# A change to a kernel

A Trainium2 kernel in raw Bass. Each change is traced through the code before it is run; then its result is given, and at the end why.

## The inputs

From the reference program:

~~~python
kernel_name = 'mk_flamingo_gated_d2_seqx_r4_fb84e5'
~~~

The reference program's inputs, by name, type and shape:

~~~text
x: float32 [16, 100, 512]
ctx_512: float32 [16, 361, 128]
g_xattn: float32 [2]
g_ffn: float32 [2]
L0_xattn_Wq: float32 [2048, 512]
L0_xattn_w_kc_q: float32 [16, 128, 384]
L0_xattn_w_kc_kv: float32 [16, 128, 128]
L0_xattn_W_qr: float32 [16, 384, 64]
L0_xattn_W_kr: float32 [16, 128, 64]
L0_xattn_Wo: float32 [512, 2048]
L0_ffn_w_gate: float32 [2048, 512]
L0_ffn_w_up: float32 [2048, 512]
L0_ffn_w_down: float32 [512, 2048]
L1_xattn_Wq: float32 [512, 512]
L1_xattn_Wkv_expand: float32 [1024, 128]
L1_xattn_Wout: float32 [512, 512]
L1_ffn_Wr: float32 [512, 7]
L1_ffn_br: float32 [7]
L1_ffn_gate_bias: float32 [7]
L1_ffn_Wup: float32 [7, 512, 512]
L1_ffn_bup: float32 [7, 512]
L1_ffn_Wgate: float32 [7, 512, 512]
L1_ffn_bgate: float32 [7, 512]
L1_ffn_Wdown: float32 [7, 512, 512]
L1_ffn_bdown: float32 [7, 512]
L1_ffn_Wsu: float32 [512, 512]
L1_ffn_bsu: float32 [512]
L1_ffn_Wsg: float32 [512, 512]
L1_ffn_bsg: float32 [512]
L1_ffn_Wsd: float32 [512, 512]
L1_ffn_bsd: float32 [512]
~~~

## The kernel

This version passes the check below. Parts that the changes do not touch are left out, as marked.

~~~python
from contextlib import ExitStack
import concourse.bass as bass
from concourse import mybir
from concourse.alu_op_type import AluOpType as ALU
F32 = mybir.dt.float32
F32R = mybir.dt.float32r
BF16 = mybir.dt.bfloat16
I32 = mybir.dt.int32
ACT = mybir.ActivationFunctionType
AX = mybir.AxisListType
B, S, D = 16, 100, 512
L, DC = 361, 128
LE = L + L % 2
KC = D // 128
EPS = 1e-5
H0, DK, CQ, R = 16, 128, 384, 64
PAIRS = H0 // 2
CB = CQ // 128
LC, LCN = 121, 3
# ... lines 20 to 43 left out
        self.mv, self.rstd, self.nmr, self.stats, self.std = (
            a[0:S] for a in (self.mv_all, self.rstd_all, self.nmr_all, self.stats_all, self.std_all))
# ... lines 46 to 49 left out
        self.ps = ctx.enter_context(nc.psum_tensor("banks", [128, 8, 512], F32))
# ... lines 51 to 63 left out
class NormSems:
    def __init__(self, core, tag):
# ... lines 66 to 68 left out
        self.rstd = core.sem(tag + "_rstd")
# ... lines 70 to 76 left out
def norm_rstd_dve(dve, core, std, rstd, tiles, earlier=0, all_rows=False):
    lo, hi = tiles.start, tiles.stop
    dve.wait_ge(std, earlier + 1)
    rows = slice(0, 128 if all_rows else S)
# ... lines 81 to 91 left out
    for k, step in enumerate(steps):
        step().then_inc(rstd, 1)
        dve.wait_ge(rstd, earlier * len(steps) + k + 1)
def norm_stats_act(act, core, s, tiles):
    act.wait_ge(s.var, len(tiles))
    act.activation(core.std[:, tiles.start:tiles.stop], core.mv[:, tiles.start:tiles.stop, 1],
                   ACT.Sqrt, bias=core.eps[0:S, 0:1]).then_inc(s.std, 1)
def latent_attention(core, x_in, x_rows, ctx_in, g_x, g_f, w_pack, rope_q, rope_k, w_ffn, w_quant):
    nc, ps = core.nc, core.ps
    tag = "la_"
    RUNS = 2 * PAIRS
    with ExitStack() as own:
        def sb(name, shape, dt=F32):
            return core.sbuf(tag + name, shape, dt, own)
# ... lines 106 to 136 left out
        RUN = 2 * CB * NT
        XN_AT = 4 * (HT - CUTS[1])
# ... lines 139 to 142 left out
        xn = [flat[0:S, i * RUN + XN_AT:i * RUN + XN_AT + D] for i in range(2)]
# ... lines 144 to 149 left out
        normed, x_t, x_high, x_low = sem("normed"), sem("x_transposed"), sem("x_high"), sem("x_low")
# ... lines 151 to 213 left out
        def tokens_of(n, run):
            cut = CUTS[n // PAIRS]
            return (cut, HT) if run else (0, cut)
        def ctx_of(n, run, low):
            lo, hi = tokens_of(n, run)
            each = 2 * (hi - lo)
            return ctx_all[:, run, low * each:(low + 1) * each].rearrange("p (h s) -> p h s", h=2)
# ... lines 221 to 226 left out
        def mixed(n, b):
            return n * PIECES + b + 1 + (b >= CUTS[n // PAIRS] // S)
        def mixed_bank():
            return ps[:, V_BANK, 0:2 * S].rearrange("p (h s) -> p h s", h=2)
        def delta(n, run, k):
            lo, hi = (v + n // PAIRS * HT for v in tokens_of(n, run))
# ... lines 233 to 241 left out
        def tile_of(n):
            return n - PAIRS if 0 <= n - PAIRS < TILES0 else None
        def tile_bank(t):
            return TILE_BANKS[0 if t < TILES0 else (t - TILES0) % len(TILE_BANKS)]
        def tile_rows(t):
            if t < TILES0:
                return core.x_all[:, PT + t % 3, :]
            return wts[0][0:rows_of_tile(t), (t - TILES0) * D:(t - TILES0 + 1) * D]
# ... lines 250 to 263 left out
        with nc.Block() as block:
            @block.sync
            def _(sp):
# ... lines 267 to 296 left out
                            load_chunk(c + 2)
                def load_tile(t):
                    sp.dma_start(tile_rows(t), x_rows[t * 128:(t + 1) * 128, :]).then_inc(f_in[t % 3], 16)
# ... lines 300 to 306 stand in the diff
                    if PAIRS + 3 <= n < PAIRS + TILES0:
                        sp.wait_ge(f_add, n - PAIRS - 2)
                        load_tile(n - PAIRS)
                    if n == RUNS:
                        sp.wait_ge(k_psum, (n - 1) * UNITS)
                        full = B * S // 128
                        sp.dma_start(wts[0][:, 0:(full - TILES0) * D].rearrange("p (t d) -> p t d", d=D),
# ... lines 314 to 318 left out
                    sp.wait_ge(k_psum, (n - 1) * UNITS)
                    if ends_half(n - 2):
                        sp.dma_start(raw_all, ctx_in[1]).then_inc(kv_loaded, 16)
                        sp.wait_ge(kv_roped, 2 * HB)
                    sp.dma_start(wts[n % 2][:], w_pack[n % PAIRS]).then_inc(w_in[n % 2], 16)
                    if n == PAIRS + 1:
                        load_chunk(0)
                        load_chunk(1)
                    refill_signs(n - 1, slice(0, 3))
                sp.wait_ge(q_out, 16 * len(chunks))
            @block.gpsimd
            def _(pool):
# ... lines 331 to 349 left out
                def rotate(half, batches):
# ... lines 351 to 355 left out
                    for b in batches:
# ... lines 357 to 365 left out
                        if half:
                            pool.wait_ge(v_psum, (PAIRS - 1) * HB + b + 1)
# ... lines 368 to 399 left out
            def _(pe):
                def turn_x(t):
# ... lines 402 to 404 left out
                    elif t >= HB:
                        pe.wait_ge(k_low, PAIRS * UNITS)
                    for k in range(KC):
                        mm = pe.transpose(ps[:, B_BANKS[t % 2], k * S:(k + 1) * S], xn[t % 2][:, k * 128:(k + 1) * 128],
                                          core.ident[0:S, 0:S])
                    mm.then_inc(x_t, 1)
                def turn_kv(n, b):
# ... lines 412 to 420 left out
                    for c in range(LCN):
                        rows = min(LC, L - c * LC)
# ... lines 423 to 425 left out
                def project(n, u, blocks=range(KC)):
# ... lines 427 to 431 left out
                    if starts_half(n) and h == 0 and 0 in blocks:
                        pe.wait_ge(x_low, n // PAIRS * HB + GB * (run + 1))
# ... lines 434 to 441 left out
                def widen(n, u, c):
# ... lines 443 to 447 left out
                    elif starts_half(n):
                        pe.wait_ge(x_low, n // PAIRS * HB + HB)
# ... lines 450 to 513 left out
                def out(n, run, k):
                    first, count = tokens_of(n, run)[0], tokens_of(n, run)[1] - tokens_of(n, run)[0]
                    if run == 0 and k == 0:
                        pe.wait_ge(v_low, n * PIECES + CUTS[n // PAIRS] // S + 1)
# ... lines 518 to 538 left out
                def turn_tile(t):
                    n = rows_of_tile(t)
                    if t < TILES0:
                        pe.wait_ge(o_add, PAIRS * OUTS)
                        pe.wait_ge(k_low, (PAIRS + t) * UNITS + 3)
# ... lines 544 to 561 left out
                def pair(n):
# ... lines 563 to 594 left out
                    if starts_half(n):
                        turn_kv(n, 6)
                        turn_kv(n, 7)
                        pe.wait_ge(kv_low, n // PAIRS * HB + HB)
# ... lines 599 to 651 left out
            def _(act):
                def norm(t):
                    if t % HB >= 2:
                        act.wait_ge(x_t, t - 1)
                    act.activation(xn[t % 2], core.x[:, t, :], ACT.Identity, bias=core.nmr[:, t:t + 1],
                                   scale=core.rstd[:, t:t + 1]).then_inc(normed, 1)
                def x_split(t):
                    act.wait_ge(x_t, t + 1)
                    act.copy(xth[:, :, t % HB * S:(t % HB + 1) * S], bank_rows(B_BANKS[t % 2])).then_inc(x_high, 1)
                def kv_split(n, b):
                    act.wait_ge(kv_t, n // PAIRS * HB + b + 1)
                    act.copy(kvh[:, b, 0:L], ps[:, KV_BANKS[b % 2], 0:L]).then_inc(kv_high, 1)
                def high(n, u):
                    act.wait_ge(a_psum, n * UNITS + u + 1)
                    if u >= 2:
                        act.wait_ge(b_psum, (n * UNITS + u - 1) * CB)
                    elif early(n):
                        act.wait_ge(b_psum, ((n - 1) * UNITS + u + 3) * CB)
                    act.copy(qh[:, u % 2, :], ps[:, unit_bank(n, u), 0:NT]).then_inc(a_high, 1)
# ... lines 671 to 682 left out
                def std(part):
                    ts = slice(PARTS[part].start, PARTS[part].stop)
                    act.wait_ge(x_var, PARTS[part].stop)
                    act.activation(core.std[:, ts], core.mv[:, ts, 1], ACT.Sqrt,
                                   bias=core.eps[0:S, 0:1]).then_inc(x_std, 1)
# ... lines 688 to 701 left out
                def pair(n):
# ... lines 703 to 729 left out
                    for s in slots(n):
                        if s < ITEMS:
# ... lines 732 to 734 left out
                            act.activation(prob[:, s % 4, 0:L], ps[0:S, s % 2, 0:L], ACT.Exp,
                                           bias=nmax[:, s % 4:s % 4 + 1],
# ... lines 737 to 802 left out
            def _(dve):
# ... lines 804 to 814 left out
                def kv_split(n, b):
                    dve.wait_ge(kv_high, n // PAIRS * HB + b + 1)
                    dve.tensor_tensor(kvl[:, b, 0:L], ps[:, KV_BANKS[b % 2], 0:L], kvh[:, b, 0:L].bitcast(F32),
                                      ALU.subtract).then_inc(kv_low, 1)
                def low(n, u):
                    dve.wait_ge(a_high, n * UNITS + u + 1)
                    dve.tensor_tensor(ql[:, u % 2, :], ps[:, unit_bank(n, u), 0:NT], qh[:, u % 2, :].bitcast(F32),
                                      ALU.subtract).then_inc(a_low, 1)
                def rope(n, u, c):
# ... lines 824 to 829 left out
                    if starts_half(n) and k == 0:
                        dve.wait_ge(x_t, n // PAIRS * HB + HB)
# ... lines 832 to 1019 left out
FIRST = 4
def rows_of_tile(t):
    return min(128, B * S - t * 128)
def quantised_ffn(core, w_quant, x_next, shared, w_att, ctx_in):
    nc, ps = core.nc, core.ps
    tag = "qf_"
    GATE, UP, DOWN = range(3)
    with ExitStack() as own:
        def sb(name, shape, dt=F32):
            return core.sbuf(tag + name, shape, dt, own)
# ... lines 1030 to 1041 left out
        XB = 3
        xn, xq = sb("xn", [128, XB, D]), sb("xn_quant", [128, 2, D], BF16)
# ... lines 1044 to 1048 left out
        consts, var, std, rstd = sem("consts"), sem("mean_var"), sem("std"), sem("rstd")
# ... lines 1050 to 1052 left out
        x_t, x_done, scales = sem("x_transposed"), sem("x_t_out"), sem("scales")
# ... lines 1054 to 1067 left out
        with nc.Block() as block:
            @block.sync
            def _(sp):
                sp.dma_start(wq[:, GATE, :], w_quant[GATE]).then_inc(loaded[GATE], 16)
                sp.dma_start(wq[:, UP, :], w_quant[UP]).then_inc(loaded[UP], 16)
                sp.dma_start(wq[:, DOWN, :], w_quant[DOWN]).then_inc(loaded[DOWN], 16)
# ... lines 1074 to 1081 left out
            def _(pool):
                pool.memset(rnd[:], ROUND).then_inc(consts, 1)
                pool.tensor_copy(identb[:], core.ident[:]).then_inc(consts, 1)
                def norm(t):
                    n = rows_of_tile(t)
                    pool.wait_ge(rstd, 6 if t < core.packed[1][0] else 12)
# ... lines 1088 to 1101 left out
            def _(pe):
                def turn_x(t):
                    n = rows_of_tile(t)
                    pe.wait_ge(n_q, t + 1)
                    if t >= FIRST:
                        if t >= FIRST + 1:
                            pe.wait_ge(o_add, t - FIRST)
# ... lines 1109 to 1113 left out
                    mm.then_inc(x_t, 1)
# ... lines 1115 to 1140 left out
                def narrow(t):
                    n = rows_of_tile(t)
                    if t == 0:
                        pe.wait_ge(loaded[DOWN], 16)
                    if t >= 2:
                        pe.wait_ge(o_add, t - 1)
                    pe.wait_ge(x_done, min(PT, t + FIRST))
# ... lines 1148 to 1167 left out
            def _(act):
                def root(lo, hi, earlier):
                    if earlier:
                        act.wait_ge(var, earlier)
                    act.activation(core.std_all[:, lo:hi], core.mv_all[:, lo:hi, 1], ACT.Sqrt,
                                   bias=core.eps[:, 0:1]).then_inc(std, 1)
                def x_turned(t):
                    act.wait_ge(x_t, t + 1)
# ... lines 1176 to 1206 left out
                x_turned(FIRST - 1)
                for t in range(PT):
# ... lines 1209 to 1211 left out
                    if t:
                        turn(t - 1)
                        if t + FIRST - 1 < PT:
                            x_turned(t + FIRST - 1)
# ... lines 1216 to 1219 left out
            def _(dve):
                def x_scales(t):
# ... lines 1222 to 1224 left out
                    dve.tensor_reduce(xmax[0:n, k], xn[0:n, t % XB, :], AX.X, ALU.max,
# ... lines 1226 to 1231 left out
                    dve.tensor_scalar(gscale[0:n, k], xscale[0:n, k], core.wscale[0:n, GATE:GATE + 1], None,
                                      ALU.mult).then_inc(scales, 1)
                    dve.tensor_scalar(uscale[0:n, k], xscale[0:n, k], core.wscale[0:n, UP:UP + 1], None,
                                      ALU.mult).then_inc(scales, 1)
                def x_quantise(t):
                    n = rows_of_tile(t)
                    dve.wait_ge(n_mul, t + 1)
                    if t >= 2:
                        dve.wait_ge(x_t, t - 1)
                    dve.tensor_scalar(xq[0:n, t % 2, :], xn[0:n, t % XB, :], ROUND, 127.0,
                                      ALU.subtract, ALU.min).then_inc(n_q, 1)
# ... lines 1243 to 1284 left out
                norm_rstd_dve(dve, core, std, rstd, range(lo), 0, True)
                dve.tensor_scalar(dscale[:], core.wscale[:, DOWN:DOWN + 1], core.gates[:, 2:3], None,
                                  ALU.mult).then_inc(n_bn, 1)
                for t in range(FIRST):
# ... lines 1289 to 1300 stand in the diff
                    dve.bn_aggr(core.mv_all[0:n, t, :], core.stats_all[0:n, t, :]).then_inc(var, 1)
                norm_rstd_dve(dve, core, std, rstd, range(lo, PT), 1, True)
                for t in range(PT):
                    dve.wait_ge(scales, 2 * t + 2)
                    for c in range(NC):
                        widen(t, c)
                        if c == 0 and FIRST <= t + FIRST - 1 < PT:
                            if t:
                                x_quantise(t + FIRST - 1)
                        if c == 1:
                            for g, steps in enumerate(((7, 8), (11, 12))):
                                if t - 1 in steps:
                                    batch_stats(g, steps.index(t - 1))
                    h_scales(t)
                    if t + FIRST < PT:
                        x_scales(t + FIRST)
# ... lines 1317 to 1323 left out
HD = D // H1
HPB = 128 // HD
A_Q, A_O, A_K, A_V = 0, KC * D, 2 * KC * D, 2 * KC * D + D
A_ALL = A_V + D
# ... lines 1328 to 1331 left out
class AttentionWeights:
    def __init__(self, core, ctx):
        self.all = core.sbuf("ca_weights", [128, A_ALL], F32, ctx, "right")[:]
        self.qh, self.ql, self.oh, self.ol = (core.sbuf("ca_" + n, [128, KC, D], F32R, ctx, "right")[:] for n in (
# ... lines 1336 to 1338 left out
        self.high = core.sem("ca_weights_high")
# ... lines 1340 to 1342 left out
    def split(self, pool, zero):
        pool.wait_ge(self.loaded, 16)
        for i, (high, low, at) in enumerate(((self.qh, self.ql, A_Q), (self.oh, self.ol, A_O))):
            hv, lv = (a.rearrange("p k d -> p (k d)") for a in (high, low))
            raw = self.all[:, at:at + KC * D]
            pool.tensor_tensor(hv, raw, zero[:, 0:1].to_broadcast([128, KC * D]), ALU.add).then_inc(self.high, 1)
            pool.wait_ge(self.high, i + 1)
            pool.tensor_tensor(lv, raw, hv.bitcast(F32), ALU.subtract)
        pool.wait_ge(self.lat_loaded, 16)
def causal_attention(core, wa, x_next):
    nc, ps = core.nc, core.ps
    tag = "ca_"
    with ExitStack() as own:
        def sb(name, shape, dt=F32):
            return core.sbuf(tag + name, shape, dt, own)
# ... lines 1358 to 1360 left out
        xn = sb("xn", [S, 2, D])
# ... lines 1362 to 1365 left out
        v = sb("values", [S, VR, D])
# ... lines 1367 to 1374 left out
        var, std, rstd = sem("mean_var"), sem("std"), sem("rstd")
        normed, x_t, x_high, x_low = sem("normed"), sem("x_transposed"), sem("x_high"), sem("x_low")
# ... lines 1377 to 1408 left out
        with nc.Block() as block:
# ... lines 1410 to 1414 left out
            def _(pool):
# ... lines 1416 to 1428 left out
                pool.wait_ge(rstd, 6)
                def norm(t):
                    if t >= 2:
                        pool.wait_ge(x_t, t - 1)
                    if t >= LATE:
                        pool.wait_ge(rstd, 12)
                    pool.tensor_scalar(xn[:, t % 2, :], core.x[:, t, :], core.rstd[:, t:t + 1],
                                       core.nmr[:, t:t + 1], ALU.mult, ALU.add).then_inc(normed, 1)
# ... lines 1437 to 1452 left out
            def _(pe):
                def front(g, k, n):
# ... lines 1455 to 1459 left out
                    if kind == "x":
# ... lines 1461 to 1465 left out
                        mm.then_inc(x_t, 1)
# ... lines 1467 to 1545 left out
            def _(act):
                def front(g, k, n):
                    kind, i = FRONT[k]
                    bank = front_bank(n)
                    if kind == "x":
                        t = g * GB + i
                        act.wait_ge(x_t, t + 1)
# ... lines 1553 to 1585 left out
                def high(b):
                    act.wait_ge(m_psum, b + 1)
                    if b >= 2:
                        act.wait_ge(o_psum, b - 1)
                    act.activation(oh[:, b % 2].rearrange("p c s -> p (c s)"), ps[:, M_BANK, 0:KC * S], ACT.Copy,
                                   scale=core.gates[:, 1:2]).then_inc(m_high, 1)
                def root(lo, hi):
                    act.wait_ge(var, hi)
                    act.activation(core.std[:, lo:hi], core.mv[:, lo:hi, 1], ACT.Sqrt,
                                   bias=core.eps[0:S, 0:1]).then_inc(std, 1)
# ... lines 1596 to 1616 left out
            def _(dve):
# ... lines 1618 to 1645 left out
                def low(b):
                    dve.wait_ge(m_high, b + 1)
                    dve.scalar_tensor_tensor(out=ol[:, b % 2].rearrange("p c s -> p (c s)"),
                                             in0=ps[:, M_BANK, 0:KC * S], scalar=core.gates[:, 1:2],
                                             in1=oh[:, b % 2].rearrange("p c s -> p (c s)").bitcast(F32),
                                             op0=ALU.mult, op1=ALU.subtract).then_inc(m_low, 1)
# ... lines 1652 to 1664 left out
                norm_rstd_dve(dve, core, std, rstd, range(LATE))
                for k in range(NF):
                    front(0, k, k)
                for s in range(SLOTS):
# ... lines 1669 to 1678 left out
                    if s == LATE_AT + GB + 1:
                        norm_rstd_dve(dve, core, std, rstd, range(LATE, B), 1)
# ... lines 1681 to 1685 left out
                    if s >= MIX_AT and (s - MIX_AT) % KC == 0 and (s - MIX_AT) // KC < B:
                        low((s - MIX_AT) // KC)
# ... lines 1688 to 1694 left out
EA = E + 1
MATS = 3
UP, GATE, DOWN = range(MATS)
# ... lines 1698 to 1700 left out
ROWS = N_TOK + BT
SH_TILES = -(-N_TOK // BT)
SH = -(-SH_TILES // 2)
RT = E + (2 * N_TOK - E) // BT
NP = (RT - E) // 2
NS = RT - 2 * NP
RB = NP + NS
# ... lines 1708 to 1714 stand in the diff
        order += [("pair", k)] * (k < NP) + [("single", k)] * (k < NS)
    return order
ROUTED = routed_order()
def is_pair(j):
    return j < SH_TILES // 2 or (j >= SH and ROUTED[j - SH][0] == "pair")
def tiles_of(j):
    return 2 if is_pair(j) else 1
def first_tile(j):
    return sum(tiles_of(i) for i in range(j))
# ... lines 1724 to 1726 left out
def place_of(j):
    kind, k = ROUTED[j - SH]
    return k if kind == "pair" else NP + k
def table_tile(j, i):
    kind, k = ROUTED[j - SH]
# ... lines 1732 to 1736 left out
def version_of(j):
    return 0 if j < SH else pairs_before(j) - pairs_before(SH) + 1
def first_block(v):
    return next(j for j in range(SH, BLOCKS) if is_pair(j) and version_of(j) == v)
# ... lines 1741 to 1744 left out
def expert_ffn(core, w_exp, b_exp, b_down, w_router, b_router, order, tokens, out):
    nc, ps = core.nc, core.ps
    tag = "ex_"
    rows = nc.dram_tensor("normed_rows", (ROWS, D), F32).ap()
    table = nc.dram_tensor("slot_table", (BT * RT, 2), I32).ap()
    with ExitStack() as own:
        def sb(name, shape, dt=F32):
            return core.sbuf(tag + name, shape, dt, own)
        def sem(name):
# ... lines 1754 to 1760 stand in the diff
        gh, gl = sb("g_high", [128, KC, BN], F32R), sb("g_low", [128, KC, BN], F32R)
        sg, gm = sb("silu_gate", [128, 2, BN]), sb("g", [128, KC, BN])
        old_x = core.x_all[:].rearrange("p b d -> p (b d)")
        raw_s = old_x[:, 0:MATS * KC * D].rearrange("p (m w) -> p m w", m=MATS)
        xs, us, gs = (old_x[:, at:at + KC * BT].rearrange("p (k n) -> p k n", k=KC)
                      for at in range(MATS * KC * D, MATS * KC * D + 3 * KC * BT, KC * BT))
        y = sb("block_out", [128, YS, D])
        zero = sb("zero_rows", [128, D])
# ... lines 1769 to 1772 left out
        bias, bsel = sb("biases", [128, EA, 2 * KC]), sb("block_biases", [128, RB + 1, 2 * KC])
        bd, bdr = sb("bias_down", [PGW, D]), sb("bias_down_parts", [PGW, D], F32R)
# ... lines 1775 to 1784 left out
        before, ones = sb("before", [S, S]), sb("ones", [S, 128])
# ... lines 1786 to 1790 left out
        shift, index = sb("shift", [128, 1]), sb("index", [128, RB])
# ... lines 1792 to 1806 left out
        x_t, x_out = sem("x_transposed"), [sem("x_t_out_even"), sem("x_t_out_odd")]
        x_routed, lt_out, lg_done = sem("x_routed"), sem("logits_t_out"), sem("logits_done")
        rows_out = [sem(f"rows_out{k}") for k in range(XR)]
# ... lines 1810 to 1822 left out
        y_added = [sem(f"y_added{k}") for k in range(YS)]
        def width(j):
            return BT * tiles_of(j)
        def new_weights(j):
            return SH <= j < BLOCKS and is_pair(j)
# ... lines 1828 to 1835 left out
        def bias_of(j, m, c):
            v = place_of(j) + 1 if j >= SH else 0
            return bsel[:, v, m * KC + c:m * KC + c + 1]
        def scale_of(j, i):
            if j < SH:
                return core.gates[:, 3:4]
            return tab[:, table_tile(j, i), 1:2].bitcast(F32)
        def rows_in(j):
# ... lines 1844 to 1849 stand in the diff
            if tile >= YS:
# ... lines 1851 to 1857 stand in the diff
        with nc.Block() as block:
# ... lines 1859 to 1864 stand in the diff
                    last = min(B - 1, (BN * j + BT * n - 1) // S)
                    for k in range(min(XR, last + 1)):
                        sp.wait_ge(rows_out[k], 16 * len(range(k, last + 1, XR)))
# ... lines 1868 to 1871 left out
                    sp.dma_start(xg[:, j % 2, 0:n, :],
                                 rows[BN * j:BN * j + BT * n, :].rearrange("(i p) d -> p i d", i=n)
                                 ).then_inc(xg_in[j % 2], 16)
                for dst, src in ((wr[:], w_router), (bias[:], b_exp),
# ... lines 1876 to 1878 left out
                    sp.dma_start(dst, src).then_inc(small_in, 16)
                sp.wait_ge(bias_zero, 1)
                for k in range(3):
# ... lines 1882 to 1888 stand in the diff
                        rows_of(0)
                    if t == 8:
                        rows_of(1)
                sp.wait_ge(consts, 2)
                sp.dma_start(rows[N_TOK:ROWS, :], zero[:]).then_inc(rows_pad, 16)
# ... lines 1894 to 1906 left out
                for j in range(SH, BLOCKS):
                    k = place_of(j)
                    e = sp.value_load(owner_i[0:1, k:k + 1], min_val=0, max_val=E - 1)
                    for m in range(MATS):
                        if is_pair(j):
                            sp.wait_ge(w_low[m], version_of(j))
                            dst, arrived = raw[:, m, :], w_in[m]
                        else:
                            i = single_before(j)
                            if m == UP:
                                sp.wait_ge(u_psum, (i + 1) * KC)
                            elif m == GATE:
# ... lines 1919 to 1923 left out
                    if j == SH:
# ... lines 1925 to 1929 left out
            def _(act):
                def high(v, m):
                    act.wait_ge(w_in[m], (v + 1) * 16)
                    if v:
                        i = pair_before(first_block(v))
                        if m == UP:
                            act.wait_ge(u_psum, (i + 1) * KC)
                        elif m == GATE:
                            act.wait_ge(g_psum, (i + 1) * KC)
                        else:
                            act.wait_ge(d_psum, first_tile(i + 1))
                    act.copy(wh[:, m, :], raw[:, m, :]).then_inc(w_high[m], 1)
                def row_norm(t):
# ... lines 1943 to 1949 stand in the diff
                    act.wait_ge(x_t, t + 1)
                    if g >= 2:
                        act.wait_ge(x_routed, g - 1)
# ... lines 1953 to 1963 left out
                def up_high(j):
                    n = width(j)
                    act.wait_ge(bias_ready, 1 if j < SH else 2)
                    for c in range(KC):
                        act.wait_ge(u_psum, j * KC + c + 1)
                        dst = uh if is_pair(j) else us
                        act.activation(dst[:, c, :], upb(j, c, n), ACT.Identity, bias=bias_of(j, UP, c)).then_inc(u_high, 1)
                        if c == 1 and new_weights(j):
                            high(version_of(j), GATE)
                def gate(j):
                    n = width(j)
                    for c in range(KC + 1):
                        if c < KC:
# ... lines 1977 to 1979 left out
                            act.activation(sg[:, c % 2, 0:n], gateb(c, n), ACT.Silu, bias=bias_of(j, GATE, c)).then_inc(g_silu, 1)
# ... lines 1981 to 1988 left out
                def first_out(j):
# ... lines 1990 to 1992 left out
                    act.activation(y[:, tile % YS, :], ps[:, 4, :], ACT.Copy, scale=scale_of(j, 0)).then_inc(y_act, 1)
                norm_stats_act(act, core, ns, range(B))
                act.wait_ge(ns.rstd, 6)
                row_norm(1)
                row_norm(3)
                for t in range(0, B, 2):
                    if t + 5 < B:
                        row_norm(t + 5)
# ... lines 2001 to 2011 stand in the diff
                for j in range(BLOCKS):
                    gate(j)
                    if j == 0:
# ... lines 2015 to 2019 left out
                    if new_weights(j + 2):
                        high(version_of(j + 2), UP)
                    if j == SH:
                        act.wait_ge(tab_in, 16)
                    first_out(j)
                    if new_weights(j + 1):
                        high(version_of(j + 1), DOWN)
# ... lines 2027 to 2029 left out
            def _(dve):
# ... lines 2031 to 2035 left out
                def low(v, m):
                    dve.wait_ge(w_high[m], v + 1)
                    dve.tensor_tensor(wl[:, m, :], raw[:, m, :], wh[:, m, :].bitcast(F32),
                                      ALU.subtract).then_inc(w_low[m], 1)
# ... lines 2040 to 2047 left out
                def up_low(j):
# ... lines 2049 to 2051 left out
                    for c in range(KC):
                        dve.wait_ge(u_high, j * KC + c + 1)
                        dve.scalar_tensor_tensor(out=ul[:, c, 0:n], in0=upb(j, c, n), scalar=bias_of(j, UP, c),
                                                 in1=uh[:, c, 0:n].bitcast(F32), op0=ALU.add,
                                                 op1=ALU.subtract).then_inc(u_low, 1)
                        if c == 1 and new_weights(j):
                            low(version_of(j), GATE)
                        if j - 1 in BIAS_AT:
                            add_bias(8 * BIAS_AT.index(j - 1) + KC + c)
                def gate(j):
                    n = width(j)
                    for c in range(KC):
# ... lines 2064 to 2070 left out
                        dve.scalar_tensor_tensor(out=gm[:, c, 0:n], in0=upb(j, c, n), scalar=bias_of(j, UP, c),
                                                 in1=sg[:, c % 2, 0:n], op0=ALU.add, op1=ALU.mult).then_inc(g_mul, 1)
                        if j in BIAS_AT:
                            add_bias(8 * BIAS_AT.index(j) + c)
# ... lines 2075 to 2078 left out
                def second_out(j):
# ... lines 2080 to 2082 left out
                    dve.tensor_scalar(y[:, tile % YS, :], ps[:, 5, :], scale_of(j, 1), None, ALU.mult).then_inc(y_dve, 1)
# ... lines 2084 to 2173 left out
                def own():
                    blocks_e = [128, RB, E]
                    at, last = seq[:, E + NP:E + RB], odd_end[:, E - 1:E]
                    step(dve.tensor_copy(index[:, 0:NP], seq[:, E:E + NP]))
                    step(dve.tensor_scalar(index[:, NP:RB], at, last, None, ALU.subtract))
                    step(dve.tensor_scalar(index[:, NP:RB], index[:, NP:RB], 0.5, -0.25, ALU.mult, ALU.add))
                    step(dve.tensor_scalar(index[:, NP:RB], index[:, NP:RB], ROUND, None, ALU.add))
                    step(dve.tensor_scalar(index[:, NP:RB], index[:, NP:RB], ROUND - NP, None, ALU.subtract))
                    step(dve.tensor_tensor(past[:], pair_end[:].unsqueeze(1).to_broadcast(blocks_e),
                                           index[:].unsqueeze(2).to_broadcast(blocks_e), ALU.is_le))
# ... lines 2184 to 2198 left out
                def choose_biases():
                    blocks_e = [128, RB, E]
                    for k in range(2 * KC):
                        step(dve.tensor_tensor(past[:], mine[:], bias[:, 0:E, k].unsqueeze(1).to_broadcast(blocks_e), ALU.mult))
# ... lines 2203 to 2207 left out
                def turned(t):
                    g = t // GB
                    dve.wait_ge(x_t, t + 1)
# ... lines 2211 to 2213 left out
                                    ps[:, t % 4, 0:KC * S].rearrange("p (k s) -> p k s", k=KC)).then_inc(x_out[1], 1)
                for t in range(B):
                    dve.bn_aggr(core.mv[:, t, :], core.stats[:, t, :]).then_inc(ns.var, 1)
# ... lines 2217 to 2224 stand in the diff
                dve.tensor_copy(bdr[:], bd[:]).then_inc(bias_split, 1)
                dve.wait_ge(bias_split, 1)
# ... lines 2227 to 2235 stand in the diff
                    if j == SH:
                        dve.wait_ge(tab_in, 16)
                    gate(j)
                    if j + 1 == SH:
# ... lines 2240 to 2242 left out
                    if new_weights(j + 2):
                        low(version_of(j + 2), UP)
# ... lines 2245 to 2249 left out
                    if tiles_of(j) == 2:
                        second_out(j)
                    if new_weights(j + 1):
                        low(version_of(j + 1), DOWN)
# ... lines 2254 to 2256 left out
            def _(pool):
# ... lines 2258 to 2262 left out
                pool.memset(tab[:, :, 1:2].bitcast(F32), 0.0).then_inc(consts, 1)
                pool.wait_ge(ns.rstd, 6)
                for t in range(0, B, 2):
# ... lines 2266 to 2272 stand in the diff
                pool.memset(ones[:], 1.0).then_inc(consts, 1)
                pool.memset(before[:], 1.0).then_inc(tri_one, 1)
                pool.wait_ge(tri_one, 2)
# ... lines 2276 to 2280 left out
                def gather(j):
                    pool.wait_ge(t_psum, j - 1)
                    for i in range(tiles_of(j)):
                        at = table_tile(j, i)
                        pool.indirect_dma_start(out=xg[:, j % 2, i, :], out_offset=None, in_=rows,
                                                in_offset=bass.IndirectOffsetOnAxis(ap=tab[:, at, 0:1], axis=0)
                                                ).then_inc(xr_in[j % 2], 16)
                def add(tile):
# ... lines 2289 to 2292 left out
                        pool.wait_ge(y_act, j + 1)
                    if j < SH:
# ... lines 2295 to 2301 stand in the diff
                                            compute_op=ALU.add).then_inc(y_added[tile % YS], 16)
                def file(k):
# ... lines 2304 to 2307 left out
                for j in range(BLOCKS):
# ... lines 2309 to 2315 left out
                    adds = list(range(added, min(added + (4 if j < SH + 1 else 2), ready))) if j >= ADD_FROM else []
                    added += len(adds)
                    if j == SH + 1:
                        for k in range(SH_TILES - YS, SH_TILES):
                            pool.wait_ge(y_added[k % YS], slot_uses(k))
                    for c in range(KC):
                        if j > SH + 1:
# ... lines 2323 to 2330 left out
                        if j in FILE_AT:
                            n = 2 * B // len(FILE_AT) // KC
                            for k in range(n):
                                file((FILE_AT.index(j) * KC + c) * n + k)
                    if SH <= j + 3 < BLOCKS:
                        if j + 3 == SH:
# ... lines 2337 to 2340 left out
                for k in range(TILES - YS, TILES):
                    pool.wait_ge(y_added[k % YS], slot_uses(k))
            @block.tensor
            def _(pe):
                passes = ((0, 0), (0, 1), (1, 0))
                def turn(j):
# ... lines 2347 to 2353 left out
                    if j - 2 in BIAS_AT:
                        pe.wait_ge(b_add, 8 * BIAS_AT.index(j - 2) + 8)
                    for i in range(tiles_of(j)):
# ... lines 2357 to 2360 left out
                def up(j):
                    n, pair = width(j), is_pair(j)
                    if pair:
                        pe.wait_ge(xb_low, pairs_before(j) + 1)
                        pe.wait_ge(w_low[UP], version_of(j) + 1)
                    else:
                        pe.wait_ge(xb_high, j + 1)
                        pe.wait_ge(s_in[UP], 16 * (singles_before(j) + 1))
                    for c in range(KC):
# ... lines 2370 to 2376 left out
                        for k in range(KC):
                            if not pair:
                                mm = pe.matmul(upb(j, c, n), mat(raw_s, UP)[:, k, cs], xs[:, k, :],
                                               start=(k == 0), stop=(k == KC - 1))
                                continue
                            for i, (a, x) in enumerate(passes):
                                mm = pe.matmul(upb(j, c, n), mat((wh, wl)[a], UP)[:, k, cs],
# ... lines 2384 to 2386 left out
                        if j - 1 in BIAS_AT:
                            down_bias(8 * BIAS_AT.index(j - 1) + KC + c)
                def gate(j):
                    n, pair = width(j), is_pair(j)
                    if pair:
                        pe.wait_ge(w_low[GATE], version_of(j) + 1)
                    else:
                        pe.wait_ge(s_in[GATE], 16 * (singles_before(j) + 1))
                    for c in range(KC):
                        if c >= 2:
                            pe.wait_ge(g_silu, j * KC + c - 1)
                        elif j and c < tiles_of(j - 1):
# ... lines 2399 to 2402 left out
                        for k in range(KC):
                            if not pair:
                                if c == 0:
                                    pe.wait_ge(u_high, j * KC + k + 1)
                                mm = pe.matmul(gateb(c, n), mat(raw_s, GATE)[:, k, cs], us[:, k, :],
# ... lines 2408 to 2411 left out
                            for i, (a, x) in enumerate(passes):
                                mm = pe.matmul(gateb(c, n), mat((wh, wl)[a], GATE)[:, k, cs], (uh, ul)[x][:, k, :],
                                               start=(k == 0 and i == 0), stop=(k == KC - 1 and i == 2))
                        mm.then_inc(g_psum, 1)
                        if j in BIAS_AT:
                            down_bias(8 * BIAS_AT.index(j) + c)
                def down(j):
                    pair = is_pair(j)
                    if pair:
                        pe.wait_ge(w_low[DOWN], version_of(j) + 1)
                    else:
                        pe.wait_ge(s_in[DOWN], 16 * (singles_before(j) + 1))
                    pe.wait_ge(g_silu, (j + 1) * KC)
                    for t in range(tiles_of(j)):
                        for k in range(KC):
                            if not pair:
                                pe.wait_ge(g_mul, j * KC + k + 1)
                                mm = pe.matmul(ps[:, 4, :], gs[:, k, :], mat(raw_s, DOWN)[:, k, :],
# ... lines 2430 to 2433 left out
                            for i, (a, x) in enumerate(passes):
                                mm = pe.matmul(ps[:, 4 + t, :], (gh, gl)[x][:, k, t * BT:(t + 1) * BT],
                                               mat((wh, wl)[a], DOWN)[:, k, :],
# ... lines 2437 to 2456 left out
                    pe.matmul(ps[0:S, 2 + t % 2, :], pgt[:, t, :], bdr[:], start=True, stop=True).then_inc(b_psum, 1)
                def turn_x(t):
                    pe.wait_ge(normed[t % 2], t // 2 + 1)
# ... lines 2460 to 2466 stand in the diff
                    for k in range(2):
                        pe.wait_ge(x_out[k], 2 * (g + 1))
                    if g >= 2:
# ... lines 2470 to 2514 left out
def build(nc, x, x_rows, ctx_rows, latents, g_xattn, g_ffn, w_pack, rope_q, rope_k, w_ffn, w_att,
          w_exp, b_exp, b_down, w_router, b_router, order, tokens, out):
    with ExitStack() as ctx:
        core = Core(nc, ctx)
        w_quant = nc.dram_tensor("ffn_signs", (3, 128, KC * DI), BF16).ap()
        x_next = nc.dram_tensor("x_tokens_next", (B * S, D), F32).ap()
# ... lines 2521 to 2533 left out
def layouts(np, inputs):
# ... lines 2535 to 2541 left out
    arrays["x_rows"] = np.ascontiguousarray(a["x"].reshape(B * S, D))
# ... lines 2543 to 2547 left out
    wq = a["L0_xattn_Wq"].reshape(PAIRS, 256, KC, 128).transpose(0, 3, 2, 1).reshape(PAIRS, 128, -1)
# ... lines 2549 to 2579 left out
    bias = np.stack([np.concatenate([a["L1_ffn_" + n], a["L1_ffn_" + m][None]], 0)
# ... lines 2581 to 2602 left out
~~~

## The check

Each version is built for the chip and then run in the instruction-level simulator with its race detector on. The run must end, and the outputs must be finite and agree with the reference within bounds. A version can fail by a data race, a semaphore race, a deadlock, NaN or inf, wrong values, a read of memory that it has not written, or a refusal by the build. The simulator fills memory that was never written with NaN and refuses most reads of bytes that still belong to an earlier tile. The race detector takes semaphore waits and drains, with what follows from them, as order. Queue order serves between TensorE's matmuls and transposes, except in the row-tile case below; on another engine it does not order a compute instruction's write after an earlier compute instruction's read, whatever the distance. It also counts as data races, when nothing orders them, two engines on one PSUM bank and 32-partition quadrant, reads included; two matmuls from different row tiles of one tiling mode into one bank and quadrant; and two Pool instructions in which different Q7 cores both read or both write the same 16 partitions, the cores being counted from each operand's start partition. A wait on an engine's compute instruction covers its earlier compute instructions. Most reads of SBUF or PSUM bytes last written under another tensor's name are refused, padding included.

## Change 1, to the kernel above

~~~diff
--- before.py
+++ after.py
@@ -300,7 +300,7 @@
                 for n in range(2, RUNS + 1):
                     refill_sums(n - 1)
                     refill_signs(n - 2, slice(3, None))
-                    if n == PAIRS + 1:
+                    if n == PAIRS + 2:
                         sp.wait_ge(x_t, B)
                         for t in range(3):
                             load_tile(t)
@@ -1289,12 +1289,11 @@
                     x_scales(t)
                     if t:
                         x_quantise(t - 1)
+                x_quantise(FIRST - 1)
                 for k in range(1, len(core.packed)):
                     for t in core.packed[k]:
                         n = rows_of_tile(t)
                         dve.bn_stats(core.stats_all[0:n, t, :], core.x_all[0:n, t, :]).then_inc(n_bn, 1)
-                    if k == 1:
-                        x_quantise(FIRST - 1)
                 for t in range(lo, PT):
                     n = rows_of_tile(t)
                     dve.wait_ge(n_bn, t - lo + 2)
@@ -1708,7 +1707,8 @@
 BLOCKS = SH + RB
 YS = 8
 PGW = 64 + EA
-XR = 6
+OWN = 6
+XR = OWN + 2 * KC
 def routed_order():
     order = []
     for k in range(max(NP, NS)):
@@ -1754,7 +1754,7 @@
             return core.sem(tag + name)
         raw = sb("raw_weights", [128, MATS, KC * D])
         wh, wl = sb("weights_high", [128, MATS, KC * D], F32R), sb("weights_low", [128, MATS, KC * D], F32R)
-        xn = sb("xn", [S, XR, D])
+        xn_own = sb("xn", [S, OWN, D])
         xg = sb("block_rows", [128, 2, 2, D])
         xbh, xbl = sb("block_t_high", [128, 2, KC, BN], F32R), sb("block_t_low", [128, 2, KC, BN], F32R)
         uh, ul = sb("u_high", [128, KC, BN], F32R), sb("u_low", [128, KC, BN], F32R)
@@ -1844,6 +1844,12 @@
             if j < SH:
                 return xg_in[j % 2], 16 * (j // 2 + 1)
             return xr_in[j % 2], 16 * sum(tiles_of(i) for i in range(SH + (SH + j) % 2, j + 1, 2))
+        def xn(t):
+            k = t % XR
+            if k < OWN:
+                return xn_own[:, k, :]
+            m, k = divmod(k - OWN, KC)
+            return raw[0:S, GATE + m, k * D:(k + 1) * D]
         def slot_uses(tile):
             return 16 * (tile // YS + 1)
         def y_wait(eng, tile):
@@ -1851,7 +1857,7 @@
                 eng.wait_ge(y_added[tile % YS], slot_uses(tile - YS))
         def second_tiles(j):
             return pairs_before(j + 1)
-        LOAD_AT = (2, 6, 10)
+        LOAD_AT = (3, 12, 15)
         BIAS_AT = (1, 2)
         FILE_AT = (1, 2, 3, 4)
         ADD_FROM = 4
@@ -1859,6 +1865,9 @@
             @block.sync
             def _(sp):
                 def load(e, m):
+                    for t in range(OWN + (m - GATE) * KC, OWN + (m - GATE + 1) * KC) if m != UP else ():
+                        sp.wait_ge(rows_out[t], 16)
+                        sp.wait_ge(x_t, t + 1)
                     sp.dma_start(raw[:, m, :], w_exp[e, m]).then_inc(w_in[m], 16)
                 def rows_of(j):
                     n = tiles_of(j)
@@ -1882,7 +1891,7 @@
                     sp.dma_start(bd[32 * k:32 * k + EA, :], b_down).then_inc(bd_in, 16)
                 for t in range(B):
                     sp.wait_ge(normed[t % 2], t // 2 + 1)
-                    sp.dma_start(rows[t * S:(t + 1) * S, :], xn[:, t % XR, :]).then_inc(rows_out[t % XR], 16)
+                    sp.dma_start(rows[t * S:(t + 1) * S, :], xn(t)).then_inc(rows_out[t % XR], 16)
                     if t in LOAD_AT:
                         load(E, LOAD_AT.index(t))
                     if t == 5:
@@ -1943,7 +1952,7 @@
                     if t >= XR:
                         act.wait_ge(rows_out[t % XR], 16 * (t // XR))
                         act.wait_ge(x_t, t - XR + 1)
-                    act.activation(xn[:, t % XR, :], core.x[:, t, :], ACT.Identity, bias=core.nmr[:, t:t + 1],
+                    act.activation(xn(t), core.x[:, t, :], ACT.Identity, bias=core.nmr[:, t:t + 1],
                                    scale=core.rstd[:, t:t + 1]).then_inc(normed[1], 1)
                 def turned(t):
                     g = t // GB
@@ -2001,11 +2010,13 @@
                     turned(t)
                     if t % GB == 2 and t > GB:
                         logits(t // GB - 1)
-                    if t in (6, 10, 14):
-                        high(0, t // 4 - 1)
+                    if t == 10:
+                        high(0, UP)
                 logits(GROUPS - 1)
                 block_high(0)
+                high(0, GATE)
                 up_high(0)
+                high(0, DOWN)
                 act.wait_ge(d_exp, 1)
                 act.activation(hit[:], hit[:], ACT.Exp).then_inc(r_exp, 1)
                 block_high(1)
@@ -2217,8 +2228,8 @@
                 norm_rstd_dve(dve, core, ns.std, ns.rstd, range(B))
                 for t in range(1, B, 2):
                     turned(t)
-                    if t in (9, 13, 15):
-                        low(0, (9, 13, 15).index(t))
+                    if t == 13:
+                        low(0, UP)
                 dve.wait_ge(small_in, 80)
                 dve.wait_ge(bd_in, 48)
                 dve.tensor_copy(bsel[:, 0, :], bias[:, E, :]).then_inc(bias_ready, 1)
@@ -2227,9 +2238,11 @@
                 dve.tensor_tensor(bdr[32:32 + EA, :], bd[32:32 + EA, :], bdr[32:32 + EA, :].bitcast(F32),
                                   ALU.subtract).then_inc(bias_split, 1)
                 block_low(0)
+                low(0, GATE)
                 choose()
                 dve.wait_ge(consts, 6)
                 up_low(0)
+                low(0, DOWN)
                 weigh()
                 block_low(1)
                 for j in range(BLOCKS):
@@ -2266,7 +2279,7 @@
                     if t >= XR:
                         pool.wait_ge(rows_out[t % XR], 16 * (t // XR))
                         pool.wait_ge(x_t, t - XR + 1)
-                    pool.tensor_scalar(xn[:, t % XR, :], core.x[:, t, :], core.rstd[:, t:t + 1],
+                    pool.tensor_scalar(xn(t), core.x[:, t, :], core.rstd[:, t:t + 1],
                                        core.nmr[:, t:t + 1], ALU.mult, ALU.add).then_inc(normed[0], 1)
                 pool.memset(pg[:], 1.0).then_inc(consts, 1)
                 pool.memset(pgr[:].bitcast(F32), 0.0).then_inc(pg_zero, 1)
@@ -2295,7 +2308,8 @@
                         pool.dma_start(out[tile * BT:(tile + 1) * BT, :], y[:, tile % YS, :],
                                        accum_op=ALU.add).then_inc(y_added[tile % YS], 16)
                         return
-                    pool.wait_ge(y_added[(tile - 1) % YS], slot_uses(tile - 1))
+                    for k in range(tile - i - tiles_of(j - 1), tile - i) if j > SH else (tile - 1,):
+                        pool.wait_ge(y_added[k % YS], slot_uses(k))
                     at = table_tile(j, i)
                     pool.indirect_dma_start(out=out, out_offset=bass.IndirectOffsetOnAxis(ap=tab[:, at, 0:1], axis=0),
                                             in_=y[:, tile % YS, :], in_offset=None,
@@ -2460,7 +2474,7 @@
                     if t >= 4:
                         pe.wait_ge(x_out[t % 2], (t - 4) // 2 + 1)
                     for k in range(KC):
-                        mm = pe.transpose(ps[:, t % 4, k * S:(k + 1) * S], xn[:, t % XR, k * 128:(k + 1) * 128],
+                        mm = pe.transpose(ps[:, t % 4, k * S:(k + 1) * S], xn(t)[:, k * 128:(k + 1) * 128],
                                           core.ident[0:S, 0:S])
                     mm.then_inc(x_t, 1)
                 def route(g):
~~~

### Trace

1. Hunks in order.
 - Latent attention, sync: the first three `load_tile` calls and their `sp.wait_ge(x_t, B)` go from iteration 9 (`PAIRS + 1`) to 10. Touches `core.x_all` slots PT..PT+2, `f_in`.
 - Quantised FFN, VectorE: `x_quantise(3)` goes ahead of all the later `bn_stats`. Touches `xq`, `n_q`, `n_bn`.
 - Expert FFN: `OWN = 6`, `XR = 14`; `xn_own` keeps 6 slots; `xn(t)` puts slots 6..9 in `raw[0:100, GATE]` and 10..13 in `raw[0:100, DOWN]`; `rows_out` grows from 6 to 14 semaphores.
 - `LOAD_AT = (3, 12, 15)`; `load` gains waits on `rows_out` and `x_t`.
 - Row norms, stores and transposes use `xn(t)`.
 - ScalarE `high(0, ·)` and VectorE `low(0, ·)`: UP in the turn loop, GATE after block 0's split, DOWN after block 0's up.
 - GpSimd `add`: a routed tile of block j > SH waits on every tile of block j-1, a pair's second tile no longer on the tile just before it.

2. Arithmetic. KC = 4, B = 16, S = 100. UP, GATE, DOWN = 0, 1, 2. Slot 6 gives divmod(0, 4) = (0, 0), so raw[0:100, 1, 0:512]; slot 9 gives columns 1536:2048; slot 13 gives raw[0:100, 2, 1536:2048]. A plane holds KC*D = 2048 columns. All is F32 in SBUF, legal for GpSimd, ScalarE, a DMA and a TensorE transpose. Tensor and function names are defined before use, and `GATE` here is the module's 1. SBUF size does not grow.

3. Does the weight load overwrite a row still needed? At t = 12, m = GATE: range(6, 10), so `rows_out[6..9]` at 16 and `x_t` at 7..10. Those stores were issued at SP iterations 6..9, before this wait. `x_t` 10 covers the transposes of rows 6..9. At t = 15, DOWN: range(10, 14), `rows_out` 10..13 and `x_t` 14. UP gets an empty tuple and holds no rows. Both readers are waited for, and the writers precede them through `normed`; closed by those two waits.

4. Can a wait be met by a different increment? `rows_out[6..13]` get one store each. `rows_out[0]` gets t = 0 and t = 14; row 14's norm waits `rows_out[0]` >= 16 and `x_t` >= 1 before its `normed`, on which SP waits before the second store. Row 15 likewise with slot 1. `rows_of(0)`: last = 255 // 100 = 2, slots 0..2 at 16. `rows_of(1)`: last = 5, slots 0..5. A last call with last = 15 asks slots 0 and 1 for len(range(0, 16, 14)) = 2, so 32, and the others for 16. Counts agree.

5. Does SP's new stall close a cycle? At t = 12 SP waits for `x_t` 10. `turn_x(9)` needs `normed[1]` >= 5 and `x_out[1]` >= (9-4)//2+1 = 3, from VectorE's odd `turned`. Norms 12 and 13 need no store; 14 and 15 need stores 0 and 1, long issued. ScalarE at t = 10 now waits only for UP, loaded at t = 3; VectorE at t = 13 waits for that copy. The old waits for the other planes inside the loop are gone. No printed wait in the turn loop depends on SP's iteration 12 or 15.

6. Later splits. ScalarE: `block_high(0)`, `high(0, GATE)`, `up_high(0)`, `high(0, DOWN)`, then `d_exp`. VectorE: `block_low(0)`, `low(0, GATE)`, `choose()`, `up_low(0)`, `low(0, DOWN)`, `weigh()`. VectorE's GATE wait needs only ScalarE's copy before `up_high(0)`. ScalarE's third `u_psum` may depend on `u_low`, which comes after that. `low(0, DOWN)` needs a copy that precedes ScalarE's `d_exp` wait. `down` and `gate` on TensorE wait `w_low[m]` >= 1, and each plane has its own semaphore, so the order among planes is free. The reload for version 1 waits `w_low[m]` >= 1, which covers both raw readers: VectorE waited on `w_high`. It closes.

7. The scatter. Example: j > SH, previous block a pair with tiles q-2 and q-1. Tile q (i = 0) waits on q-2 and q-1; tile q+1 (i = 1) gives range(q-2, q), the same. At j = SH the old `tile - 1` stays. So only the two tiles of one pair block are unordered. The Trainium skill's DMA page warns that an accumulate loses another's write to the same bytes in between. Do two tiles of one block name one row? `owner_i[0:1, k:k + 1]` gives a block one expert, and a token goes to an expert once, so real rows are disjoint. Padding rows from N_TOK on could coincide only if both tiles hold padding at one partition, such as an entirely unused pair block. The table's filling and the draw are left out, so this stays open as a small risk. Semaphores are per y slot, so the two scatters share none.

8. Quantised FFN. `x_quantise(3)` waits `n_mul` 4 and `x_t` 2, writes `xq[1]`. `x_scales(3)` ran at the end of the loop over FIRST, so row 3 is normalised already. Could its multiply wait for something now placed later? Before, the call already preceded `bn_aggr` and the second `norm_rstd_dve`, so neither `var` nor `rstd` 12 could have been needed. Only packed[1]'s `bn_stats` moved behind it; they increment `n_bn`, whose printed later wait is VectorE's own, with the same totals. ScalarE's lines there are left out, but its multiply of tile 3 has no printed link to these statistics.

9. Latent tiles. Removed from iteration 9 is `x_t` >= 16. What still follows it there: `k_psum` >= 8*UNITS, the `raw_all` load, `kv_roped` >= 2*HB, `wts[1]`, `load_chunk(0)` and (1). `wts[1]` is guarded by `k_psum`. If the chunk buffers or `raw_all` shared bytes with x or `xn`, the dropped wait would matter; their allocation is left out. The tiles themselves keep the `x_t` wait before overwriting x slots 13..15.

10. Is tile 0 too late? `tile_of(8)` is 0, and its transpose waits `k_low` >= 8*UNITS+3, in pair 8. SP reaches the load after iteration 9's waits (`k_psum` >= 8*UNITS, all of pair 7; `kv_roped` 16), then `refill_sums(9)` and `refill_signs(8, slice(3, None))`. The load is still before SP's wait for 9*UNITS, so it needs no pair 8 `k_psum` from that line. A cycle needs one of the refills on this path to depend on work queued behind tile 0; refill waits are left out. Tile 3 at iteration 11 waits `f_add` >= 1, after tile 0 has been loaded at 10. Nothing printed makes a cycle.

11. Eight more semaphores draw on the 256 that the skill's overview gives a NeuronCore; the total cannot be formed from the printed lines.

12. Weighing: no certain fault emerges. The riskiest new access is writing normalised rows into `raw`, closed by `sp.wait_ge(rows_out[t], 16)` and `sp.wait_ge(x_t, t + 1)`. Remaining risks are a hang from the later tile load, then a race in a pair's scatters or from the dropped `x_t` wait, then semaphore space. The forecast is a pass, with moderate confidence.

Verdict before the run: it passes the check (chance of passing: 62 in 100).

### Result

The version passed the check. It also gave the right result on a Trainium2 chip.

## Why change 1 passed

A near version failed with a data race:

~~~text
RaceCondition: Single-core race (core 0)
WRITE(residual) without proper synchronization with prior op READ(residual) which is Activation instruction #501, but this WRITE is only synchronized with Activation instructions through #499. The current op is SDMA packets on HWDGE queue of SP (qSPDynamicHW) engines 0,1,2,3,4,5,6,7,8,9,10,11,12,13,14,15 (#53 on engine 0).
[cut]
~~~

From that version to this one:

~~~diff
--- before.py
+++ after.py
@@ -301,4 +301,8 @@
                     refill_sums(n - 1)
                     refill_signs(n - 2, slice(3, None))
+                    if n == PAIRS + 2:
+                        sp.wait_ge(x_t, B)
+                        for t in range(3):
+                            load_tile(t)
                     if PAIRS + 3 <= n < PAIRS + TILES0:
                         sp.wait_ge(f_add, n - PAIRS - 2)
@@ -319,6 +323,4 @@
                     sp.dma_start(wts[n % 2][:], w_pack[n % PAIRS]).then_inc(w_in[n % 2], 16)
                     if n == PAIRS + 1:
-                        for t in range(3):
-                            load_tile(t)
                         load_chunk(0)
                         load_chunk(1)
~~~

The place most likely to break is `load_tile` in the latent attention: an SP DMA that writes `tile_rows(t)`, that is `core.x_all[:, PT + t % 3, :]`, over token rows. ScalarE's `norm` reads `core.x[:, t, :]` in `act.activation(xn[t % 2], core.x[:, t, :], ...)`. The line that keeps it right is `sp.wait_ge(x_t, B)` ahead of the three loads in iteration `PAIRS + 2`. `x_t` counts finished transposes of `xn`, each of which consumes a norm's output, so 16 of them put every norm's read before the writes. (`turn_x`'s wait on `normed` is left out.)

The near version issued these loads in iteration `PAIRS + 1`, after the `w_pack` DMA and with no `x_t` wait. The waits printed there, `k_psum` at 8*UNITS and `kv_roped` at 2*HB, do not cover all of the second half's norms: the last two, `norm(14)` and `norm(15)`, can still be running. The message fits: SP's write to `residual` was ordered only through Activation #499, while #501 had read it. It does not name the source line; #501 is likely a late `norm`.

The deciding rule, from the check and the message, is that a DMA write over bytes that another engine's compute instruction has read needs a path of waits or drains from that read. The passing kernel before the change had the same wait, in iteration `PAIRS + 1`.

The trace in hindsight. The forecast was right. Step 9 decided it where it mattered: "The tiles themselves keep the `x_t` wait before overwriting x slots 13..15" names the line that the near version lacked. Step 12 ranked the `raw` rows as riskiest instead; those are also closed, by step 3's two waits.



Steps 7, 9, 10 and 11 left doubts over left-out lines. The run settles that the later tile load closes no cycle, that the `x_t` wait dropped from iteration 9 exposes no detected race in `raw_all` or the chunk buffers, and that the semaphores fit. For a pair block's two scatters it shows no fault for the inputs used; other inputs were not run.

To carry over. When a DMA that overwrites a live buffer is moved to another loop iteration, check that the wait covering the buffer's last readers on another engine moves with it, and that the waits at the new place reach the last of those readers.
